# A change to a kernel

A Trainium2 kernel in raw Bass. Each change is traced through the code before it is run; then its result is given, and at the end why.

## The inputs

From the reference program:

~~~python
kernel_name = 'mk_adj_resnorm_d2_adj_r2_3b7705'
~~~

The reference program's inputs, by name, type and shape:

~~~text
x: float32 [4096, 256]
adj: int32 [4096, 4096]
L0_gnn_W_self: float32 [256, 256]
L0_gnn_b_self: float32 [256]
L0_gnn_W_nb: float32 [256, 256]
L0_gnn_b_nb: float32 [256]
L0_gnn_W_comb: float32 [512, 256]
L0_gnn_b_comb: float32 [256]
L1_gnn_WQ: float32 [256, 256]
L1_gnn_WK: float32 [256, 256]
L1_gnn_WV: float32 [256, 256]
L1_gnn_we: float32 [1, 32]
L1_gnn_be: float32 [1]
~~~

## The kernel

This version passes the check below. Parts that the changes do not touch are left out, as marked.

~~~python
from contextlib import ExitStack
import concourse.bass as bass
from concourse import mybir
ALU = mybir.AluOpType
ACT = mybir.ActivationFunctionType
F32 = mybir.dt.float32
F16 = mybir.dt.float16
I32 = mybir.dt.int32
U32 = mybir.dt.uint32
U16 = mybir.dt.uint16
BF16 = mybir.dt.bfloat16
AX_X = mybir.AxisListType.X
AX_XY = mybir.AxisListType.XY
P = 128
N = 4096
D = 256
HEADS = 8
HD = D // HEADS
TILES = N // P
KC = D // P
SCALING = HD ** -0.5
EPS = 1e-5
BIG = 1e30
CHUNKS = 8
CW = N // CHUNKS
SLOTS = 16
EB = 6
EDGES = EB * P
HALF = N // 2
SKIP = 2 * N
GT = 4
GROUPS = TILES // GT
GB = GT * EB
PT = 2
PAIRS = TILES // PT
PB = PT * EB
QW = D + HEADS
KVW = 2 * D
INFO = 2 + SLOTS
class At:
    def __init__(self, i, off, step=2):
        self.i, self.off, self.step = i, off, step
    def lin(self, a, b=0):
        c = a * self.off + b
        return c if self.i is None else self.i * (a * self.step) + c
    def back(self, n):
        return At(self.i, self.off - n, self.step)
def wait(eng, sem, value):
    if not isinstance(value, int) or value > 0:
        eng.wait_ge(sem, value)
def sparse_layer1(nc, g, dr):
    ctx = ExitStack()
    with ctx:
        def sb(name, shape, dt=F32):
            return ctx.enter_context(nc.sbuf_tensor(name, shape, dt))
        def sem(name):
            return ctx.enter_context(nc.semaphore(name))
        bank = g.bank
# ... lines 59 to 64 left out
        top = sb("p1_top", [P, GT, SLOTS])
# ... lines 66 to 71 left out
        sel = sb("p1_sel", [P, GT, EDGES], F16)
        selT = sb("p1_selT", [P, GB, P])
# ... lines 74 to 98 left out
        s_mk, s_key, s_found, s_top = sem("p1_mk_ready"), sem("p1_key_ready"), sem("p1_found_ready"), sem("p1_top_ready")
        s_deg, s_start, s_rstd, s_info, s_sel = sem("p1_deg_ready"), sem("p1_start_ready"), sem("p1_rstd"), sem("p1_info_ready"), sem("p1_sel_ready")
        s_einfo, s_ix, s_colu, s_selT = sem("p1_einfo_ready"), sem("p1_index_steps"), sem("p1_colu_ready"), sem("p1_selT_ready")
# ... lines 102 to 105 left out
        def hold(eng):
            g.hold(eng)
        iota_e = g.iota_e
        def group(a, ahead):
            if a.i is None and not 0 <= a.off + ahead < GROUPS:
                return None
            return a.back(-ahead)
        def steps(eng, step):
            for q in range(3):
                step(eng, At(None, q))
            with eng.Fori(0, (GROUPS - 4) // 2) as i:
                for half in range(2):
                    step(eng, At(i, 3 + half))
            for q in range(GROUPS - 1, GROUPS + 2):
                step(eng, At(None, q))
        with nc.Block() as block:
            def sp_group(sp, a):
                for k in range(GT):
                    wait(sp, s_mk, a.lin(GT, k + 1 - GT))
                    if a.i is not None:
                        hold(sp)
                    sp.dma_start(adjt[:, k, :], dr.adj[bass.ds(a.lin(GT * P, k * P), P), :]).then_inc(s_adj[k], 16)
            @block.sync
            def _(sp):
                sp_group(sp, At(None, 0))
                sp_group(sp, At(None, 1))
                with sp.Fori(1, GROUPS // 2) as i:
                    for half in range(2):
                        sp_group(sp, At(i, half))
            def pool_group(pool, a):
                for k in range(GT):
                    if k == 0:
                        pool.wait_ge(s_colu, a.lin(1, 1))
                    wait(pool, s_agg, a.lin(GT, k + 1 - GT))
                    if a.i is not None:
                        hold(pool)
                    for b in range(EB):
                        pool.indirect_dma_start(out=xg[:, k, b, :], out_offset=None, in_=dr.x,
                                                in_offset=bass.IndirectOffsetOnAxis(ap=colu[:, a.off % 2, k * EB + b:k * EB + b + 1], axis=0),
                                                bounds_check=N - 1, oob_is_err=False).then_inc(s_gather[k], 16)
# ... lines 146 to 161 left out
            def act_mask(act, a, k):
                act.wait_ge(s_adj[k], a.lin(16, 16))
                wait(act, s_key, a.lin(GT, k - 1))
                act.activation(mk[:, k % 2, :], adjt[:, k, :], ACT.Sign).then_inc(s_mk, 1)
            def act_means(act, a):
                for k in range(GT):
                    act.wait_ge(s_agg, a.lin(GT, (k | 1) + 1))
                    if k == 0:
                        act.wait_ge(s_colu, a.lin(1, 1))
                        wait(act, s_x1, a.lin(GT, 0))
                    act.activation(agg[:, k, :], bank[k // 2][:, (k % 2) * D:(k % 2 + 1) * D], ACT.Copy,
                                   scale=rdeg[:, a.off % 2, k:k + 1]).then_inc(s_aggsb, 1)
            def act_operands(act, a, tiles):
                for k in tiles:
                    act.wait_ge(s_T, a.lin(GT, k + 1))
                    wait(act, s_lin, a.lin(GT, k - 1))
                    act.activation(xaT[:, k % 2, :, :].rearrange("p c r -> p (c r)"), bank[2 + k % 2][:, :], ACT.Copy).then_inc(s_Tc, 1)
# ... lines 179 to 202 left out
            def act_selT(act, a):
                for j in range(GB // 8):
                    act.wait_ge(s_selps, a.lin(3, j + 1))
                    act.activation(selT[:, 8 * j:8 * j + 8, :].rearrange("p b r -> p (b r)"), bank[4 + j][:, :].bitcast(F16), ACT.Copy).then_inc(s_selT, 1)
            def act_load_x(act, a):
                act.dma_start(xt[:, a.off % 2, :, :], dr.x.rearrange("(t p) d -> p t d", p=P)[:, bass.ds(a.lin(GT), GT), :]).then_inc(s_x[a.off % 2], 16)
# ... lines 209 to 280 left out
            def pe_starts(pe, a):
                pe.wait_ge(s_deg, a.lin(1, 1))
                pe.matmul(bank[7][:, GB * INFO:GB * INFO + GT], g.below[:, :], deg_h[:, :], start=True, stop=True).then_inc(s_start, 1)
            def pe_info(pe, a):
                pe.wait_ge(s_info, a.lin(1, 1))
                pe.wait_ge(s_sel, a.lin(2, 2))
                for b in range(GB):
                    last = pe.matmul(bank[7][:, b * INFO:(b + 1) * INFO], sel[:, b // EB, (b % EB) * P:(b % EB + 1) * P],
                                     info[:, b // EB, :], start=True, stop=True)
                last.then_inc(s_einfo, 1)
            def pe_selT(pe, a):
                wait(pe, s_qkvc, a.lin(GT, -GT))
                for b in range(GB):
                    last = pe.transpose(bank[4 + b // 8][:, :].bitcast(F16)[:, (b % 8) * P:(b % 8 + 1) * P],
                                        sel[:, b // EB, (b % EB) * P:(b % EB + 1) * P], g.identh[:, :])
                    if b % 8 == 7:
                        last.then_inc(s_selps, 1)
            def pe_sums(pe, a, tiles):
                pe.wait_ge(s_selT, a.lin(3, 3))
                wait(pe, s_y, a.lin(GT, 0))
                for k in tiles:
                    pe.wait_ge(s_gather[k], a.lin(16 * EB, 16 * EB))
                    for b in range(EB):
                        last = pe.matmul(bank[k // 2][:, (k % 2) * D:(k % 2 + 1) * D], selT[:, k * EB + b, :], xg[:, k, b, :],
                                         start=(b == 0), stop=(b == EB - 1))
                    last.then_inc(s_agg, 1)
# ... lines 307 to 321 left out
            def x_count(a):
                return 16 * (a.off // 2 + 1) if a.i is None else a.i * 16 + 16 * (a.off // 2 + 1)
            def pe_linear(pe, a, k):
                pe.wait_ge(s_Tc, a.lin(GT, k + 1))
                reg = bank[k // 2][:, (k % 2) * D:(k % 2 + 1) * D]
                for c in range(2 * KC):
                    pe.matmul(reg, xaT[:, k % 2, c, :], g.w_fused[:, c, :], start=(c == 0), stop=False)
                pe.matmul(reg, g.ones[:, :], g.b_fused[:, :], start=False, stop=True).then_inc(s_lin, 1)
# ... lines 330 to 365 left out
            def _(pe):
                pe_prep(pe)
                steps(pe, pe_step)
                pe.wait_ge(s_flag, 4)
                pe.matmul(bank[7][0:1, 0:1], g.over[:, 3:4], g.ones_col[:, :], start=True, stop=True).then_inc(s_flag, 1)
            def dve_prep(dve):
                for i in range(5):
                    dve.wait_ge(s_wtr, i + 1)
                    dve.tensor_copy(g.w_t[:, i, :, :].rearrange("p c n -> p (c n)"), bank[i][:, :]).then_inc(s_wtc, 1)
                dve.wait_ge(s_fuse, 1)
                for half in range(2):
                    dve.tensor_copy(g.w_fused[:, half * KC:(half + 1) * KC, :].rearrange("p c n -> p (c n)"),
                                    bank[5 + half][:, :]).then_inc(s_fusec, 1)
                dve.tensor_copy(g.b_fused[:, :], bank[7][0:1, 0:D]).then_inc(s_fusec, 1)
                dve.tensor_copy(g.w_en[:, :, :].rearrange("p c h -> p (c h)"), bank[0][:, 0:KC * HEADS]).then_inc(s_fusec, 1)
                dve.tensor_scalar(g.be_row[:, :], g.ones[0:1, 0:HEADS], g.be_col[0:1, :], None, ALU.mult).then_inc(s_fusec, 1)
# ... lines 382 to 412 left out
            def dve_index(dve, a):
# ... lines 414 to 419 left out
                def step(j):
                    dve.wait_ge(s_ix, a.lin(n, j))
# ... lines 422 to 426 left out
                hold(dve)
                dve.tensor_reduce(deg, nz[:, :, :], AX_X, ALU.add).then_inc(s_ix, 1)
                dve_top(dve, a, GT - 1, 1)
                step(2)
                hold(dve)
                dve.tensor_copy(deg_h[:, :], deg).then_inc(s_deg, 1)
                dve.tensor_scalar(deg1[:, :], deg, 1.0, None, ALU.max).then_inc(s_ix, 1)
                dve_top(dve, a, GT - 1, 2)
                dve.wait_ge(s_top, a.lin(3 * GT, 3 * GT))
                dve.tensor_scalar(info[:, :, 2:INFO], top[:, :, :], -(1.0 + HALF), None, ALU.add).then_inc(s_info, 1)
                dve.tensor_scalar(deg_half[:, :], deg, 0.5, None, ALU.subtract).then_inc(s_ix, 1)
                step(3)
                dve.reciprocal(rdeg[:, a.off % 2, :], deg1[:, :])
# ... lines 440 to 458 left out
                dve.tensor_tensor(slotm, g.iota_s[:, :].unsqueeze(1).to_broadcast([P, GB, SLOTS]),
                                  slot_e[:, :].unsqueeze(2).to_broadcast([P, GB, SLOTS]), ALU.is_equal).then_inc(s_ix, 1)
                dve.tensor_scalar(g.shift_all[:, bass.ds(a.lin(GB), GB)], slot_e[:, :], 0.0, SLOTS - 1.0, ALU.max, ALU.min)
                step(6)
                dve.tensor_tensor(cs[:, :, :], slotm, e[:, :, 2:INFO], ALU.mult).then_inc(s_ix, 1)
                step(7)
                dve.tensor_reduce(colr[:, :], cs[:, :, :], AX_X, ALU.add).then_inc(s_ix, 1)
# ... lines 466 to 470 left out
            def dve_tail(dve, a):
# ... lines 472 to 489 left out
                dve.wait_ge(s_rstd, a.lin(1, 1))
                wait(dve, s_x1store, a.lin(16, 0))
                for k in range(GT):
                    dve.tensor_scalar(x1[:, k, :], y[:, k, :], mv[:, k, 0:1], rs[:, 2, k:k + 1], ALU.subtract, ALU.mult).then_inc(s_x1, 1)
            def dve_step(dve, a):
                here, before = group(a, 0), group(a, -2)
# ... lines 496 to 506 left out
            def dve_flag(dve):
# ... lines 508 to 520 left out
                dve.wait_ge(s_flag, 5)
                dve.tensor_scalar(g.flag[:, :], bank[7][0:1, 0:1], 1.0, None, ALU.mult).then_inc(s_flag, 1)
                dve.wait_ge(s_flag, 6)
            @block.vector
            def _(dve):
                dve.wait_ge(s_const, g.N_CONST + 2)
                steps(dve, dve_step)
                dve_flag(dve)
def sparse_layer2(nc, g, dr, m):
    bank = g.bank
    hold = g.hold
    def ring(a, j):
        return (PB // 2 * (a.off % 2) + j) % 4
    def sp_pair(sp, a, load, store):
        if load is not None:
            half = load.off % 2
            wait(sp, m.s_em, load.lin(1, -1))
            hold(sp)
            sp.dma_start(m.qt[:, half, :, :], dr.q.rearrange("(t p) d -> p t d", p=P)[:, bass.ds(load.lin(PT), PT), :]).then_inc(m.s_q[half], 16)
            wait(sp, m.s_res, load.lin(PT, -PT))
            hold(sp)
            sp.dma_start(m.x1t[:, half, :, :], dr.x1.rearrange("(t p) d -> p t d", p=P)[:, bass.ds(load.lin(PT), PT), :]).then_inc(m.s_x1[half], 16)
        if store is not None:
            sp.wait_ge(m.s_out, store.lin(PT, PT))
            hold(sp)
            sp.dma_start(dr.out.rearrange("(t p) d -> p t d", p=P)[:, bass.ds(store.lin(PT), PT), :], m.o_sb[:, :, :]).then_inc(m.s_store, 16)
    def count(a):
        c = 16 * (a.off // 2 + 1)
        return c if a.i is None else a.i * 16 + c
    def pool_gather(pool, a):
        half = a.off % 2
        pool.wait_ge(m.s_colu, a.lin(1, 1))
        wait(pool, m.s_prod, a.lin(PB // 2, -(PB // 2)))
        wait(pool, m.s_vw, a.lin(1, -1))
        hold(pool)
        for b in range(PB):
            pool.indirect_dma_start(out=m.kv[:, half, b, :], out_offset=None, in_=dr.kv,
                                    in_offset=bass.IndirectOffsetOnAxis(ap=m.colu[:, half, b:b + 1], axis=0),
                                    bounds_check=N - 1, oob_is_err=False).then_inc(m.s_gather[half], 16)
    def pool_weigh(pool, a):
        half = a.off % 2
        pool.wait_ge(m.s_w, a.lin(1, 1))
        wait(pool, m.s_o, a.lin(1, 0))
        pool.tensor_tensor(m.vw[:, :, :].rearrange("p b (h d) -> p b h d", d=HD),
                           m.kv[:, half, :, D:KVW].rearrange("p b (h d) -> p b h d", d=HD),
                           m.w[:, :, :].unsqueeze(3).to_broadcast([P, PB, HEADS, HD]), ALU.mult).then_inc(m.s_vw, 1)
    def act_sel(act, a):
        act.wait_ge(m.s_sel, a.lin(2, 2))
        wait(act, m.s_qe, a.lin(PB // 2, 0))
        act.activation(m.sel32[:, :, :], m.sel[:, a.off % 2, :, :], ACT.Copy).then_inc(m.s_sel32, 1)
    def act_selT(act, a):
        for j in range(2):
            act.wait_ge(m.s_selps, a.lin(2, j + 1))
            n = min(8, PB - 8 * j)
            act.activation(m.selT[:, a.off % 2, 8 * j:8 * j + n, :].rearrange("p b r -> p (b r)"),
                           bank[6][:, :].bitcast(F16)[:, 0:n * P], ACT.Copy).then_inc(m.s_selT, 1)
    def act_exp(act, a):
        act.wait_ge(m.s_sm, a.lin(6, 3))
        act.activation(m.att[:, :, :], m.att[:, :, :], ACT.Exp).then_inc(m.s_exp, 1)
    def act_sqrt(act, a):
        act.wait_ge(m.s_ln, a.lin(3, 3))
        act.activation(m.rs[:, 1, :], m.rs[:, 0, :], ACT.Sqrt).then_inc(m.s_sqrt, 1)
    def pe_queries(pe, a):
        half = a.off % 2
        pe.wait_ge(m.s_sel32, a.lin(1, 1))
        pe.wait_ge(m.s_q[half], count(a))
        for j in range(PB // 2):
            wait(pe, m.s_prod, a.lin(PB // 2, j - 3))
            for b in (2 * j, 2 * j + 1):
                last = pe.matmul(bank[ring(a, j)][:, (b % 2) * D:(b % 2 + 1) * D],
                                 m.sel32[:, b // EB, (b % EB) * P:(b % EB + 1) * P], m.qt[:, half, b // EB, 0:D],
                                 start=True, stop=True)
            last.then_inc(m.s_qe, 1)
    def pe_scores(pe, a):
        pe.wait_ge(m.s_rhs, a.lin(1, 1))
        pe.wait_ge(m.s_selT, a.lin(2, 2))
        for t in range(PT):
            for b in range(EB):
                last = pe.matmul(bank[4][:, t * P:(t + 1) * P], m.selT[:, a.off % 2, t * EB + b, :],
                                 m.rhs[:, t * EB + b, :], start=(b == 0), stop=(b == EB - 1))
        last.then_inc(m.s_s, 1)
    def pe_hard(pe, a):
        pe.wait_ge(m.s_hard, a.lin(1, 1))
        for b in range(PB):
            last = pe.matmul(bank[5][:, b * 2 * HEADS:(b + 1) * 2 * HEADS],
                             m.sel[:, a.off % 2, b // EB, (b % EB) * P:(b % EB + 1) * P],
                             m.hard[:, b // EB, :], start=True, stop=True)
        last.then_inc(m.s_hg, 1)
    def pe_selT(pe, a, j):
        pe.wait_ge(m.s_sel, a.lin(2, 2))
        wait(pe, m.s_selT, a.lin(2, j))
        for b in range(8 * j, min(8 * j + 8, PB)):
            last = pe.transpose(bank[6][:, :].bitcast(F16)[:, (b % 8) * P:(b % 8 + 1) * P],
                                m.sel[:, a.off % 2, b // EB, (b % EB) * P:(b % EB + 1) * P], g.identh[:, :])
        last.then_inc(m.s_selps, 1)
    def pe_sum(pe, a):
        pe.wait_ge(m.s_vw, a.lin(1, 1))
        wait(pe, m.s_res, a.lin(PT, 0))
        for t in range(PT):
            for b in range(EB):
                last = pe.matmul(bank[7][:, t * D:(t + 1) * D], m.selT[:, a.off % 2, t * EB + b, :],
                                 m.vw[:, t * EB + b, :], start=(b == 0), stop=(b == EB - 1))
        last.then_inc(m.s_o, 1)
    def dve_lists(dve, a):
        half = a.off % 2
        dve.tensor_copy(m.colu[:, half, :], g.colu_all[:, bass.ds(a.lin(PB), PB)]).then_inc(m.s_colu, 1)
        wait(dve, m.s_selT, a.lin(2, -2))
        hold(dve)
        for k in range(PT):
            last = dve.tensor_scalar(m.sel[:, half, k, :], g.iota_e[:, :], g.start_all[:, bass.ds(a.lin(PT, k), 1)],
                                     g.end_all[:, bass.ds(a.lin(PT, k), 1)], ALU.max, ALU.min)
        last.then_inc(m.s_sel, 1)
        dve.wait_ge(m.s_sel, a.lin(2, 1))
        dve.tensor_tensor(m.sel[:, half, :, :], m.sel[:, half, :, :], g.iota_e[:, :].unsqueeze(1).to_broadcast([P, PT, EDGES]),
                          ALU.is_equal).then_inc(m.s_sel, 1)
    def dve_products(dve, a):
        half = a.off % 2
        dve.wait_ge(m.s_gather[half], gathered(a))
        for j in range(PB // 2):
            dve.wait_ge(m.s_qe, a.lin(PB // 2, j + 1))
            dve.tensor_tensor(m.prod[:, 2 * j:2 * j + 2, :], bank[ring(a, j)][:, :].rearrange("p (b d) -> p b d", d=D),
                              m.kv[:, half, 2 * j:2 * j + 2, 0:D], ALU.mult).then_inc(m.s_prod, 1)
        dve.wait_ge(m.s_prod, a.lin(PB // 2, PB // 2))
        dve.tensor_reduce(m.se[:, :, :], m.prod[:, :, :].rearrange("p b (h d) -> p b h d", d=HD), AX_X, ALU.add).then_inc(m.s_se, 1)
        for k in range(PT):
            deg = g.deg_all[:, bass.ds(a.lin(PT, k), 1)]
            dve.tensor_scalar(m.past[:, 0, k, :], g.iota_s[:, :], deg, -BIG, ALU.is_ge, ALU.mult)
            dve.scalar_tensor_tensor(m.past[:, 1, k, :], g.iota_s[:, :], deg, g.two_to[:, :], ALU.is_lt, ALU.mult).then_inc(m.s_past, 1)
        dve.wait_ge(m.s_se, a.lin(1, 1))
        dve.tensor_tensor(m.rhs[:, :, :].rearrange("p b (h s) -> p b h s", h=HEADS),
                          g.slot_all[:, bass.ds(a.lin(PB), PB), :].unsqueeze(2).to_broadcast([P, PB, HEADS, SLOTS]),
                          m.se[:, :, :].unsqueeze(3).to_broadcast([P, PB, HEADS, SLOTS]), ALU.mult).then_inc(m.s_rhs, 1)
        dve.wait_ge(m.s_past, a.lin(2, 2))
        dve.tensor_tensor(m.em[:, :, :].rearrange("p t (h s) -> p t h s", h=HEADS),
                          m.past[:, 0, :, :].unsqueeze(2).to_broadcast([P, PT, HEADS, SLOTS]),
                          m.qt[:, half, :, D:QW].unsqueeze(3).to_broadcast([P, PT, HEADS, SLOTS]), ALU.add).then_inc(m.s_em, 1)
    def gathered(a):
        c = 16 * PB * (a.off // 2 + 1)
        return c if a.i is None else a.i * (16 * PB) + c
    def dve_softmax(dve, a):
        def by_head(x):
            return x.rearrange("p t (h s) -> p t h s", h=HEADS)
        def over_slots(x):
            return x.unsqueeze(3).to_broadcast([P, PT, HEADS, SLOTS])
        att = by_head(m.att[:, :, :])
        dve.wait_ge(m.s_s, a.lin(1, 1))
        dve.wait_ge(m.s_em, a.lin(1, 1))
        dve.tensor_tensor(m.att[:, :, :], bank[4][:, 0:PT * P].rearrange("p (t n) -> p t n", n=P), m.em[:, :, :], ALU.add).then_inc(m.s_sm, 1)
        dve.wait_ge(m.s_sm, a.lin(6, 1))
        dve.tensor_reduce(m.mx[:, 0, :, :], att, AX_X, ALU.max).then_inc(m.s_sm, 1)
        dve.wait_ge(m.s_sm, a.lin(6, 2))
        dve.tensor_tensor(att, att, over_slots(m.mx[:, 0, :, :]), ALU.subtract).then_inc(m.s_sm, 1)
        dve.wait_ge(m.s_exp, a.lin(1, 1))
        dve.tensor_reduce(m.mx[:, 1, :, :], att, AX_X, ALU.add).then_inc(m.s_sm, 1)
        dve.wait_ge(m.s_sm, a.lin(6, 4))
        dve.reciprocal(m.mx[:, 2, :, :], m.mx[:, 1, :, :]).then_inc(m.s_sm, 1)
        dve.wait_ge(m.s_sm, a.lin(6, 5))
        dve.tensor_tensor(att, att, over_slots(m.mx[:, 2, :, :]), ALU.mult).then_inc(m.s_sm, 1)
        dve.wait_ge(m.s_sm, a.lin(6, 6))
        dve.tensor_reduce(m.mx[:, 3, :, :], att, AX_X, ALU.max).then_inc(m.s_top, 1)
        dve.wait_ge(m.s_top, a.lin(3, 1))
        dve.tensor_tensor(by_head(m.top[:, :, :]), att, over_slots(m.mx[:, 3, :, :]), ALU.is_equal).then_inc(m.s_top, 1)
        dve.wait_ge(m.s_top, a.lin(3, 2))
        dve.tensor_tensor(by_head(m.top[:, :, :]), by_head(m.top[:, :, :]),
                          m.past[:, 1, :, :].unsqueeze(2).to_broadcast([P, PT, HEADS, SLOTS]), ALU.mult).then_inc(m.s_top, 1)
        dve.wait_ge(m.s_top, a.lin(3, 3))
        with nc.allow_low_precision("whole numbers up to 255"):
            dve.tensor_reduce(m.hard[:, :, :], m.top[:, :, :].rearrange("p t (n s) -> p t n s", s=8), AX_X, ALU.add).then_inc(m.s_hard, 1)
    def dve_weights(dve, a):
        dve.wait_ge(m.s_hg, a.lin(1, 1))
        bits = bank[5][:, 0:PB * 2 * HEADS].rearrange("p (b h n) -> p b h n", h=HEADS, n=2)
        dve.tensor_scalar(m.high[:, :, :], bits[:, :, :, 1], 256.0, None, ALU.mult).then_inc(m.s_bits, 1)
        dve.wait_ge(m.s_bits, a.lin(4, 1))
        dve.tensor_tensor(m.code[:, :, :], m.high[:, :, :], bits[:, :, :, 0], ALU.add).then_inc(m.s_bits, 1)
        dve.wait_ge(m.s_bits, a.lin(4, 2))
        dve.tensor_tensor(m.code[:, :, :], m.code[:, :, :],
                          g.shift_all[:, bass.ds(a.lin(PB), PB)].unsqueeze(2).to_broadcast([P, PB, HEADS]),
                          ALU.logical_shift_right).then_inc(m.s_bits, 1)
        dve.wait_ge(m.s_bits, a.lin(4, 3))
        dve.tensor_scalar(m.code[:, :, :], m.code[:, :, :], 1, None, ALU.bitwise_and).then_inc(m.s_bits, 1)
        wait(dve, m.s_vw, a.lin(1, 0))
        dve.wait_ge(m.s_bits, a.lin(4, 4))
        dve.tensor_copy(m.w[:, :, :], m.code[:, :, :]).then_inc(m.s_w, 1)
    def dve_norm(dve, a):
        half = a.off % 2
        dve.wait_ge(m.s_o, a.lin(1, 1))
        dve.wait_ge(m.s_x1[half], count(a))
        wait(dve, m.s_out, a.lin(PT, 0))
        for k in range(PT):
            dve.scalar_tensor_tensor(m.y[:, k, :], bank[7][:, k * D:(k + 1) * D], 1.0 / HEADS, m.x1t[:, half, k, :],
                                     ALU.mult, ALU.add).then_inc(m.s_res, 1)
        dve.wait_ge(m.s_res, a.lin(PT, PT))
        for k in range(PT):
            last = dve.bn_stats(m.stats[:, k, :], m.y[:, k, :])
        last.then_inc(m.s_ln, 1)
        dve.wait_ge(m.s_ln, a.lin(3, 1))
        hold(dve)
        for k in range(PT):
            last = dve.bn_aggr(m.mv[:, k, :], m.stats[:, k, :])
        last.then_inc(m.s_ln, 1)
        dve.wait_ge(m.s_ln, a.lin(3, 2))
        dve.tensor_scalar(m.rs[:, 0, :], m.mv[:, :, 1], EPS, None, ALU.add).then_inc(m.s_ln, 1)
    def dve_apply(dve, a):
        dve.wait_ge(m.s_sqrt, a.lin(1, 1))
        dve.reciprocal(m.rs[:, 2, :], m.rs[:, 1, :]).then_inc(m.s_rstd, 1)
        wait(dve, m.s_store, a.lin(16, 0))
        dve.wait_ge(m.s_rstd, a.lin(1, 1))
        for k in range(PT):
            dve.tensor_scalar(m.o_sb[:, k, :], m.y[:, k, :], m.mv[:, k, 0:1], m.rs[:, 2, k:k + 1], ALU.subtract, ALU.mult).then_inc(m.s_out, 1)
    def steps(eng, body):
        for q in range(2):
            body(eng, At(None, q))
        with eng.Fori(0, (PAIRS - 2) // 2) as i:
            for half in range(2):
                body(eng, At(i, 2 + half))
        for q in range(PAIRS, PAIRS + 2):
            body(eng, At(None, q))
    def there(a, back):
        if a.i is None and not 0 <= a.off - back < PAIRS:
            return None
        return a.back(back)
    def sync(sp):
        def body(sp, a):
            sp_pair(sp, a, there(a, 0), there(a, 2))
        steps(sp, body)
        sp.wait_ge(m.s_store, 16 * PAIRS)
    def gpsimd(pool):
        pool.memset(m.kv[:, :, :, :], 0.0).then_inc(m.s_kvz, 1)
        pool.wait_ge(m.s_kvz, 1)
        pool_gather(pool, At(None, 0))
        def body(pool, a):
            if (b := there(a, 1)) is not None:
                pool_weigh(pool, b)
            if (b := there(a, -1)) is not None:
                pool_gather(pool, b)
# ... lines 756 to 760 left out
        for q in range(PAIRS - 2, PAIRS + 1):
            body(pool, At(None, q))
    def scalar(act):
        act_sel(act, At(None, 0))
        act_selT(act, At(None, 0))
        def body(act, a):
            if (b := there(a, 2)) is not None:
                act_sqrt(act, b)
            if (b := there(a, -1)) is not None:
                act_sel(act, b)
                act_selT(act, b)
            if (b := there(a, 0)) is not None:
                act_exp(act, b)
        for q in range(2):
            body(act, At(None, q))
        with act.Fori(0, (PAIRS - 4) // 2) as i:
            for half in range(2):
                body(act, At(i, 2 + half))
        for q in range(PAIRS - 2, PAIRS + 2):
            body(act, At(None, q))
    def tensor(pe):
        def body(pe, a):
            if (b := there(a, 0)) is not None:
                pe_queries(pe, b)
            if (b := there(a, 1)) is not None:
                pe_sum(pe, b)
            if (b := there(a, -1)) is not None:
                pe_selT(pe, b, 0)
            if (b := there(a, 0)) is not None:
                pe_scores(pe, b)
            if (b := there(a, -1)) is not None:
                pe_selT(pe, b, 1)
            if (b := there(a, 0)) is not None:
                pe_hard(pe, b)
        pe_selT(pe, At(None, 0), 0)
        pe_selT(pe, At(None, 0), 1)
        for q in range(2):
            body(pe, At(None, q))
        with pe.Fori(0, (PAIRS - 4) // 2) as i:
            for half in range(2):
                body(pe, At(i, 2 + half))
        for q in range(PAIRS - 2, PAIRS + 1):
            body(pe, At(None, q))
    def vector(dve):
        dve_lists(dve, At(None, 0))
        def body(dve, a):
            if (b := there(a, 1)) is not None:
                dve_weights(dve, b)
            if (b := there(a, -1)) is not None:
                dve_lists(dve, b)
            if (b := there(a, 2)) is not None:
                dve_norm(dve, b)
            if (b := there(a, 0)) is not None:
                dve_products(dve, b)
            if (b := there(a, 2)) is not None:
                dve_apply(dve, b)
            if (b := there(a, 0)) is not None:
                dve_softmax(dve, b)
        for q in range(3):
            body(dve, At(None, q))
        with dve.Fori(0, (PAIRS - 4) // 2) as i:
            for half in range(2):
                body(dve, At(i, 3 + half))
        for q in range(PAIRS - 1, PAIRS + 2):
            body(dve, At(None, q))
    return dict(sync=sync, gpsimd=gpsimd, scalar=scalar, tensor=tensor, vector=vector)
def dense_layers(nc, g, dr, m):
    def agg_sync(sp):
        sp.dma_start(m.x_all[:, :, :], dr.x.rearrange("(t p) d -> p t d", p=P)).then_inc(m.s_xall, 16)
        with sp.Fori(0, TILES) as t:
            sp.dma_start(m.adjt[:, :], dr.adj[bass.ds(t * P, P), :]).then_inc(m.s_adj, 16)
            sp.wait_ge(m.s_aggs, t + 1)
            g.hold(sp)
            sp.dma_start(dr.agg[bass.ds(t * P, P), :], m.agg_sb[:, :]).then_inc(m.s_aggst, 16)
            sp.wait_ge(m.s_aggst, t * 16 + 16)
            g.hold(sp)
    def agg_vector(dve):
        with dve.Fori(0, TILES) as t:
            dve.wait_ge(m.s_adj, t * 16 + 16)
            dve.tensor_scalar(m.mask[:, :], m.adjt[:, :], 0.0, None, ALU.is_gt).then_inc(m.s_mask, 1)
            dve.wait_ge(m.s_mask, t + 1)
            dve.tensor_reduce(m.deg[:, 0:1], m.mask[:, :], AX_X, ALU.add).then_inc(m.s_deg, 1)
            dve.wait_ge(m.s_deg, t * 3 + 1)
            dve.tensor_scalar(m.deg[:, 1:2], m.deg[:, 0:1], 1.0, None, ALU.max).then_inc(m.s_deg, 1)
            dve.wait_ge(m.s_deg, t * 3 + 2)
            dve.reciprocal(m.deg[:, 2:3], m.deg[:, 1:2]).then_inc(m.s_deg, 1)
            for b in range(4):
                dve.wait_ge(m.s_mT, t * 4 + (b + 1))
# ... lines 849 to 851 left out
            dve.wait_ge(m.s_deg, t * 3 + 3)
            dve.tensor_scalar(m.agg_sb[:, :], g.bank[4][:, 0:D], m.deg[:, 2:3], None, ALU.mult).then_inc(m.s_aggs, 1)
    def agg_tensor(pe):
        pe.wait_ge(m.s_xall, 16)
# ... lines 856 to 904 left out
    def tail_vector(dve):
        with dve.Fori(0, TILES) as t:
# ... lines 907 to 919 left out
            dve.wait_ge(m.s_sq, t * 2 + 2)
            dve.tensor_scalar(m.x1[:, :], m.y[:, :], m.st[:, 6:7], m.st[:, 10:11], ALU.subtract, ALU.mult).then_inc(m.s_x1, 1)
            dve.wait_ge(m.s_x1T, t + 1)
            dve.tensor_copy(m.x1T[:, :, :].rearrange("p c r -> p (c r)"), g.bank[2][:, 0:D]).then_inc(m.s_x1Tc, 1)
# ... lines 924 to 926 left out
    def tail_scalar(act):
        with act.Fori(0, TILES) as t:
            act.wait_ge(m.s_ln, t * 4 + 4)
            act.activation(m.st[:, 9:10], m.st[:, 8:9], ACT.Sqrt).then_inc(m.s_sq, 1)
# ... lines 931 to 1005 left out
    def att_scalar(act):
        with act.Fori(0, HEADS) as h:
            with act.Fori(0, TILES) as t:
                n = h * TILES + t
                act.wait_ge(m.s_smx, n * 6 + 2)
                act.activation(m.sc[:, :], m.sc[:, :], ACT.Exp, bias=m.sm[:, 0:1], accum_out=m.sm[:, 1:2]).then_inc(m.s_exp, 1)
    def fin_sync(sp):
        with sp.Fori(0, TILES) as t:
            sp.dma_start(m.xa[:, 0, :], dr.x1[bass.ds(t * P, P), :]).then_inc(m.s_fl, 16)
            sp.dma_start(m.xa[:, 1, :], dr.att[bass.ds(t * P, P), :]).then_inc(m.s_fl, 16)
            sp.wait_ge(m.s_fy, t + 1)
            g.hold(sp)
            sp.dma_start(dr.out[bass.ds(t * P, P), :], m.x1[:, :]).then_inc(m.s_fst, 16)
            sp.wait_ge(m.s_fst, t * 16 + 16)
            g.hold(sp)
# ... lines 1021 to 1035 left out
    def fin_scalar(act):
        with act.Fori(0, TILES) as t:
            act.wait_ge(m.s_fln, t * 4 + 4)
            act.activation(m.st[:, 9:10], m.st[:, 8:9], ACT.Sqrt).then_inc(m.s_fsq, 1)
    def sync(sp):
        agg_sync(sp)
        tail_sync(sp)
        att_sync(sp)
        fin_sync(sp)
    def tensor(pe):
        agg_tensor(pe)
        tail_tensor(pe)
        att_tensor(pe)
    def vector(dve):
        agg_vector(dve)
        tail_vector(dve)
        att_vector(dve)
        fin_vector(dve)
    def scalar(act):
        tail_scalar(act)
        att_scalar(act)
        fin_scalar(act)
# ... lines 1058 to 1060 left out
def gnn_kernel(nc, x, adj, W_self, b_self, W_nb, b_nb, W_comb, b_comb, WQ, WK, WV, we, be, out):
    ctx = ExitStack()
    with ctx:
        def dram(name, shape):
            return nc.dram_tensor(name, shape, F32, kind="Internal").ap()
# ... lines 1066 to 1069 left out
        dr.agg, dr.qT, dr.kT, dr.v, dr.att = (dram("agg_d", [N, D]), dram("qT_d", [D, N]), dram("kT_d", [D, N]),
                                              dram("v_d", [N, D]), dram("att_d", [N, D]))
        def sb(stack, name, shape, dt=F32):
            return stack.enter_context(nc.sbuf_tensor(name, shape, dt))
        def sem(name):
            return ctx.enter_context(nc.semaphore(name))
# ... lines 1076 to 1078 left out
        g.identh = sb(ctx, "g_identh", [P, P], F16)
        g.two_to = sb(ctx, "g_two_to", [P, SLOTS])
# ... lines 1081 to 1084 left out
        g.iota_s = sb(ctx, "g_iota_s", [P, SLOTS])
# ... lines 1086 to 1097 left out
        g.deg_all = sb(ctx, "g_deg_all", [P, TILES])
# ... lines 1099 to 1106 left out
        g.bank = [ctx.enter_context(nc.psum_tensor(f"bank{i}", [P, 512], F32)) for i in range(8)]
        g.held = {}
        def hold(eng):
            name = str(eng.engine)
            if name not in g.held:
                g.held[name] = ctx.enter_context(nc.semaphore(f"held{len(g.held)}"))
            eng.sem_inc(g.held[name], 1)
        g.hold = hold
        g.N_CONST = 15 + SLOTS
        def constants(pool, s_const):
            pool.memset(g.ident[:, :], 0.0).then_inc(s_const, 1)
            pool.memset(g.identb[:, :], 0.0).then_inc(s_const, 1)
            pool.memset(g.identh[:, :], 0.0).then_inc(s_const, 1)
            for s in range(SLOTS):
                pool.memset(g.two_to[:, s:s + 1], float(1 << (s % 8))).then_inc(s_const, 1)
            pool.memset(g.below[:, :], 1.0).then_inc(s_const, 1)
            pool.memset(g.ones[:, :], 1.0).then_inc(s_const, 1)
            pool.memset(g.ones_col[:, :], 1.0).then_inc(s_const, 1)
            pool.memset(g.we_heads[:, :, :], 0.0).then_inc(s_const, 1)
            pool.wait_ge(s_const, 7 + SLOTS)
            for eye in (g.ident, g.identb, g.identh):
                pool.affine_select(out=eye[:, :], in_=eye[:, :], compare_op=ALU.not_equal, fill=1.0, base=0,
# ... lines 1129 to 1132 left out
            pool.iota(g.iota_e[:, :], [[1, EDGES]], base=0, channel_multiplier=0, **loose).then_inc(s_const, 1)
            pool.iota(g.iota_s[:, :], [[1, SLOTS]], base=0, channel_multiplier=0, **loose).then_inc(s_const, 1)
            pool.iota(g.iota_r1[:, :], [[1, P]], base=1, channel_multiplier=0, **loose).then_inc(s_const, 1)
            pool.iota(g.edge_no[:, :], [[0, GT], [P, EB]], base=0, channel_multiplier=1, **loose).then_inc(s_const, 1)
        g.constants = constants
        sparse_layer1(nc, g, dr)
        m = Names()
        with ExitStack() as stack:
# ... lines 1141 to 1144 left out
            m.vw = sb(stack, "p2_vw", [P, PB, D])
            m.sel = sb(stack, "p2_sel", [P, 2, PT, EDGES], F16)
            m.sel32 = sb(stack, "p2_sel32", [P, PT, EDGES])
            m.selT = sb(stack, "p2_selT", [P, 2, PB, P])
            m.prod = sb(stack, "p2_prod", [P, PB, D])
            m.se = sb(stack, "p2_se", [P, PB, HEADS])
            m.rhs = sb(stack, "p2_rhs", [P, PB, P])
            m.past = sb(stack, "p2_past", [P, 2, PT, SLOTS])
            m.em = sb(stack, "p2_em", [P, PT, P])
            m.att = sb(stack, "p2_att", [P, PT, P])
            m.mx = sb(stack, "p2_mx", [P, 4, PT, HEADS])
            m.top = sb(stack, "p2_top", [P, PT, P])
            m.hard = sb(stack, "p2_hard", [P, PT, 2 * HEADS], F16)
            m.high = sb(stack, "p2_high", [P, PB, HEADS])
# ... lines 1159 to 1166 left out
        m.s_res = sem("p2_res")
# ... lines 1168 to 1172 left out
        m.s_vw = sem("p2_vw")
        m.s_w = sem("p2_w")
        m.s_o = sem("p2_o")
        m.s_sel = sem("p2_sel")
        m.s_sel32 = sem("p2_sel32")
        m.s_selT = sem("p2_selT")
# ... lines 1179 to 1188 left out
        m.s_past = sem("p2_past")
        m.s_top = sem("p2_top")
        m.s_bits = sem("p2_bits")
        m.s_selps = sem("p2_selps")
        m.s_rstd = sem("p2_rstd")
        m.s_q, m.s_x1, m.s_gather = ([ctx.enter_context(nc.semaphore(f"p2_{n}{half}")) for half in range(2)]
# ... lines 1195 to 1243 left out
        d.s_o = sem("d_o")
# ... lines 1245 to 1262 left out
            def either(eng, part):
                over = eng.value_load(g.flag[0:1, 0:1], min_val=0, max_val=3)
                with eng.If(over > 0):
                    if slow[part] is not None:
                        slow[part](eng)
                with eng.Else():
                    fast[part](eng)
            @block.sync
            def _(sp):
                either(sp, "sync")
            @block.gpsimd
            def _(pool):
                either(pool, "gpsimd")
            @block.scalar
            def _(act):
                either(act, "scalar")
            @block.tensor
            def _(pe):
                either(pe, "tensor")
            @block.vector
            def _(dve):
                either(dve, "vector")
_INS = ['x', 'adj', 'L0_gnn_W_self', 'L0_gnn_b_self', 'L0_gnn_W_nb', 'L0_gnn_b_nb', 'L0_gnn_W_comb', 'L0_gnn_b_comb',
        'L1_gnn_WQ', 'L1_gnn_WK', 'L1_gnn_WV', 'L1_gnn_we', 'L1_gnn_be']
def kernel(**inputs):
# ... lines 1288 to 1293 left out
    for name in _INS:
        a = _np.ascontiguousarray(inputs[name])
        arrays[f"in_{name}"] = a
        args.append(nc.dram_tensor(f"in_{name}", a.shape, _mybir.dt.from_np(a.dtype), kind="ExternalInput").ap())
    args.append(nc.dram_tensor("out_0", (N, D), _mybir.dt.float32, kind="ExternalOutput").ap())
# ... lines 1299 to 1301 left out
~~~

## The check

Each version is built for the chip and then run in the instruction-level simulator with its race detector on. The run must end, and the outputs must be finite and agree with the reference within bounds. A version can fail by a data race, a semaphore race, a deadlock, NaN or inf, wrong values, a read of memory that it has not written, or a refusal by the build. The simulator fills memory that was never written with NaN and refuses most reads of bytes that still belong to an earlier tile.

## Change 1, to the kernel above

~~~diff
--- before.py
+++ after.py
@@ -560,7 +560,7 @@
     def pool_weigh(pool, a):
         half = a.off % 2
         pool.wait_ge(m.s_w, a.lin(1, 1))
-        wait(pool, m.s_o, a.lin(1, 0))
+        wait(pool, m.s_o, a.lin(PT, 0))
         pool.tensor_tensor(m.vw[:, :, :].rearrange("p b (h d) -> p b h d", d=HD),
                            m.kv[:, half, :, D:KVW].rearrange("p b (h d) -> p b h d", d=HD),
                            m.w[:, :, :].unsqueeze(3).to_broadcast([P, PB, HEADS, HD]), ALU.mult).then_inc(m.s_vw, 1)
@@ -613,17 +613,19 @@
             last = pe.transpose(bank[6][:, :].bitcast(F16)[:, (b % 8) * P:(b % 8 + 1) * P],
                                 m.sel[:, a.off % 2, b // EB, (b % EB) * P:(b % EB + 1) * P], g.identh[:, :])
         last.then_inc(m.s_selps, 1)
-    def pe_sum(pe, a):
+    def pe_sum(pe, a, tiles):
         pe.wait_ge(m.s_vw, a.lin(1, 1))
         wait(pe, m.s_res, a.lin(PT, 0))
-        for t in range(PT):
+        for t in tiles:
             for b in range(EB):
                 last = pe.matmul(bank[7][:, t * D:(t + 1) * D], m.selT[:, a.off % 2, t * EB + b, :],
                                  m.vw[:, t * EB + b, :], start=(b == 0), stop=(b == EB - 1))
-        last.then_inc(m.s_o, 1)
-    def dve_lists(dve, a):
+            last.then_inc(m.s_o, 1)
+    def dve_indices(dve, a):
         half = a.off % 2
         dve.tensor_copy(m.colu[:, half, :], g.colu_all[:, bass.ds(a.lin(PB), PB)]).then_inc(m.s_colu, 1)
+    def dve_sel(dve, a):
+        half = a.off % 2
         wait(dve, m.s_selT, a.lin(2, -2))
         hold(dve)
         for k in range(PT):
@@ -642,26 +644,21 @@
                               m.kv[:, half, 2 * j:2 * j + 2, 0:D], ALU.mult).then_inc(m.s_prod, 1)
         dve.wait_ge(m.s_prod, a.lin(PB // 2, PB // 2))
         dve.tensor_reduce(m.se[:, :, :], m.prod[:, :, :].rearrange("p b (h d) -> p b h d", d=HD), AX_X, ALU.add).then_inc(m.s_se, 1)
-        for k in range(PT):
-            deg = g.deg_all[:, bass.ds(a.lin(PT, k), 1)]
-            dve.tensor_scalar(m.past[:, 0, k, :], g.iota_s[:, :], deg, -BIG, ALU.is_ge, ALU.mult)
-            dve.scalar_tensor_tensor(m.past[:, 1, k, :], g.iota_s[:, :], deg, g.two_to[:, :], ALU.is_lt, ALU.mult).then_inc(m.s_past, 1)
         dve.wait_ge(m.s_se, a.lin(1, 1))
         dve.tensor_tensor(m.rhs[:, :, :].rearrange("p b (h s) -> p b h s", h=HEADS),
                           g.slot_all[:, bass.ds(a.lin(PB), PB), :].unsqueeze(2).to_broadcast([P, PB, HEADS, SLOTS]),
                           m.se[:, :, :].unsqueeze(3).to_broadcast([P, PB, HEADS, SLOTS]), ALU.mult).then_inc(m.s_rhs, 1)
-        dve.wait_ge(m.s_past, a.lin(2, 2))
         dve.tensor_tensor(m.em[:, :, :].rearrange("p t (h s) -> p t h s", h=HEADS),
-                          m.past[:, 0, :, :].unsqueeze(2).to_broadcast([P, PT, HEADS, SLOTS]),
+                          m.past[:, bass.ds(a.lin(PT), PT), :].unsqueeze(2).to_broadcast([P, PT, HEADS, SLOTS]),
                           m.qt[:, half, :, D:QW].unsqueeze(3).to_broadcast([P, PT, HEADS, SLOTS]), ALU.add).then_inc(m.s_em, 1)
     def gathered(a):
         c = 16 * PB * (a.off // 2 + 1)
         return c if a.i is None else a.i * (16 * PB) + c
-    def dve_softmax(dve, a):
-        def by_head(x):
-            return x.rearrange("p t (h s) -> p t h s", h=HEADS)
-        def over_slots(x):
-            return x.unsqueeze(3).to_broadcast([P, PT, HEADS, SLOTS])
+    def by_head(x):
+        return x.rearrange("p t (h s) -> p t h s", h=HEADS)
+    def over_slots(x):
+        return x.unsqueeze(3).to_broadcast([P, PT, HEADS, SLOTS])
+    def dve_exponent(dve, a):
         att = by_head(m.att[:, :, :])
         dve.wait_ge(m.s_s, a.lin(1, 1))
         dve.wait_ge(m.s_em, a.lin(1, 1))
@@ -670,6 +667,8 @@
         dve.tensor_reduce(m.mx[:, 0, :, :], att, AX_X, ALU.max).then_inc(m.s_sm, 1)
         dve.wait_ge(m.s_sm, a.lin(6, 2))
         dve.tensor_tensor(att, att, over_slots(m.mx[:, 0, :, :]), ALU.subtract).then_inc(m.s_sm, 1)
+    def dve_choice(dve, a):
+        att = by_head(m.att[:, :, :])
         dve.wait_ge(m.s_exp, a.lin(1, 1))
         dve.tensor_reduce(m.mx[:, 1, :, :], att, AX_X, ALU.add).then_inc(m.s_sm, 1)
         dve.wait_ge(m.s_sm, a.lin(6, 4))
@@ -681,8 +680,8 @@
         dve.wait_ge(m.s_top, a.lin(3, 1))
         dve.tensor_tensor(by_head(m.top[:, :, :]), att, over_slots(m.mx[:, 3, :, :]), ALU.is_equal).then_inc(m.s_top, 1)
         dve.wait_ge(m.s_top, a.lin(3, 2))
-        dve.tensor_tensor(by_head(m.top[:, :, :]), by_head(m.top[:, :, :]),
-                          m.past[:, 1, :, :].unsqueeze(2).to_broadcast([P, PT, HEADS, SLOTS]), ALU.mult).then_inc(m.s_top, 1)
+        slots = m.top[:, :, :].rearrange("p t (h s) -> p (t h) s", s=SLOTS)
+        dve.tensor_tensor(slots, slots, g.two_to[:, :].unsqueeze(1).to_broadcast([P, PT * HEADS, SLOTS]), ALU.mult).then_inc(m.s_top, 1)
         dve.wait_ge(m.s_top, a.lin(3, 3))
         with nc.allow_low_precision("whole numbers up to 255"):
             dve.tensor_reduce(m.hard[:, :, :], m.top[:, :, :].rearrange("p t (n s) -> p t n s", s=8), AX_X, ALU.add).then_inc(m.s_hard, 1)
@@ -703,7 +702,7 @@
         dve.tensor_copy(m.w[:, :, :], m.code[:, :, :]).then_inc(m.s_w, 1)
     def dve_norm(dve, a):
         half = a.off % 2
-        dve.wait_ge(m.s_o, a.lin(1, 1))
+        dve.wait_ge(m.s_o, a.lin(PT, PT))
         dve.wait_ge(m.s_x1[half], count(a))
         wait(dve, m.s_out, a.lin(PT, 0))
         for k in range(PT):
@@ -764,13 +763,13 @@
         act_sel(act, At(None, 0))
         act_selT(act, At(None, 0))
         def body(act, a):
-            if (b := there(a, 2)) is not None:
-                act_sqrt(act, b)
+            if (b := there(a, 0)) is not None:
+                act_exp(act, b)
             if (b := there(a, -1)) is not None:
                 act_sel(act, b)
                 act_selT(act, b)
-            if (b := there(a, 0)) is not None:
-                act_exp(act, b)
+            if (b := there(a, 2)) is not None:
+                act_sqrt(act, b)
         for q in range(2):
             body(act, At(None, q))
         with act.Fori(0, (PAIRS - 4) // 2) as i:
@@ -780,20 +779,23 @@
             body(act, At(None, q))
     def tensor(pe):
         def body(pe, a):
+            if (b := there(a, 1)) is not None:
+                pe_sum(pe, b, (0,))
             if (b := there(a, 0)) is not None:
-                pe_queries(pe, b)
-            if (b := there(a, 1)) is not None:
-                pe_sum(pe, b)
+                pe_scores(pe, b)
             if (b := there(a, -1)) is not None:
                 pe_selT(pe, b, 0)
-            if (b := there(a, 0)) is not None:
-                pe_scores(pe, b)
+            if (b := there(a, 1)) is not None:
+                pe_sum(pe, b, (1,))
             if (b := there(a, -1)) is not None:
                 pe_selT(pe, b, 1)
             if (b := there(a, 0)) is not None:
                 pe_hard(pe, b)
+            if (b := there(a, -1)) is not None:
+                pe_queries(pe, b)
         pe_selT(pe, At(None, 0), 0)
         pe_selT(pe, At(None, 0), 1)
+        pe_queries(pe, At(None, 0))
         for q in range(2):
             body(pe, At(None, q))
         with pe.Fori(0, (PAIRS - 4) // 2) as i:
@@ -802,26 +804,37 @@
         for q in range(PAIRS - 2, PAIRS + 1):
             body(pe, At(None, q))
     def vector(dve):
-        dve_lists(dve, At(None, 0))
+        dve.tensor_tensor(m.past[:, :, :], g.iota_s[:, :].unsqueeze(1).to_broadcast([P, TILES, SLOTS]),
+                          g.deg_all[:, :].unsqueeze(2).to_broadcast([P, TILES, SLOTS]), ALU.is_ge).then_inc(m.s_past, 1)
+        dve_indices(dve, At(None, 0))
+        dve_indices(dve, At(None, 1))
+        dve_sel(dve, At(None, 0))
+        dve.wait_ge(m.s_past, 1)
+        dve.tensor_scalar(m.past[:, :, :], m.past[:, :, :], -BIG, None, ALU.mult).then_inc(m.s_past, 1)
+        dve.wait_ge(m.s_past, 2)
         def body(dve, a):
-            if (b := there(a, 1)) is not None:
-                dve_weights(dve, b)
+            if (b := there(a, 0)) is not None:
+                dve_products(dve, b)
             if (b := there(a, -1)) is not None:
-                dve_lists(dve, b)
+                dve_sel(dve, b)
+            if (b := there(a, 0)) is not None:
+                dve_exponent(dve, b)
             if (b := there(a, 2)) is not None:
                 dve_norm(dve, b)
             if (b := there(a, 0)) is not None:
-                dve_products(dve, b)
+                dve_choice(dve, b)
             if (b := there(a, 2)) is not None:
                 dve_apply(dve, b)
+            if (b := there(a, -2)) is not None:
+                dve_indices(dve, b)
             if (b := there(a, 0)) is not None:
-                dve_softmax(dve, b)
+                dve_weights(dve, b)
         for q in range(3):
             body(dve, At(None, q))
-        with dve.Fori(0, (PAIRS - 4) // 2) as i:
+        with dve.Fori(0, (PAIRS - 5) // 2) as i:
             for half in range(2):
                 body(dve, At(i, 3 + half))
-        for q in range(PAIRS - 1, PAIRS + 2):
+        for q in range(3 + (PAIRS - 5) // 2 * 2, PAIRS + 2):
             body(dve, At(None, q))
     return dict(sync=sync, gpsimd=gpsimd, scalar=scalar, tensor=tensor, vector=vector)
 def dense_layers(nc, g, dr, m):
@@ -1149,7 +1162,7 @@
             m.prod = sb(stack, "p2_prod", [P, PB, D])
             m.se = sb(stack, "p2_se", [P, PB, HEADS])
             m.rhs = sb(stack, "p2_rhs", [P, PB, P])
-            m.past = sb(stack, "p2_past", [P, 2, PT, SLOTS])
+            m.past = sb(stack, "p2_past", [P, TILES, SLOTS])
             m.em = sb(stack, "p2_em", [P, PT, P])
             m.att = sb(stack, "p2_att", [P, PT, P])
             m.mx = sb(stack, "p2_mx", [P, 4, PT, HEADS])
~~~

### Trace

1. The diff, in order:
- `pool_weigh`: the wait on `m.s_o` becomes `a.lin(PT, 0)`.
- `pe_sum(pe, a, tiles)`: one `s_o` increment per tile; touches bank 7, `m.selT`, `m.vw`.
- `dve_lists` splits into `dve_indices` (`m.colu`) and `dve_sel` (`m.sel`).
- `dve_products` loses the `past` computation; `m.em` reads `m.past[:, bass.ds(a.lin(PT), PT), :]`.
- `dve_softmax` splits into `dve_exponent` and `dve_choice`; `m.top` is multiplied by `g.two_to`.
- `dve_norm` waits `s_o` at `a.lin(PT, PT)`.
- ACT body: exp, sel and selT, sqrt. PE body: sum tile 0, scores, selT 0, sum tile 1, selT 1, hard, queries of the next pair. DVE body: products, sel, exponent, norm, choice, apply, indices, weights.
- The DVE loop is `(PAIRS - 5) // 2`; `m.past` becomes `[P, TILES, SLOTS]`.

2. Counts of `s_o`. Each pair now adds PT = 2. `dve_norm` for pair 0 needs 2, for pair 7 needs 16, for pair 15 needs 32. `pool_weigh` for pair 1 needs 2, so both tiles of pair 0 have read `m.vw`. These agree.

3. Loop cover on DVE. PAIRS is 16, so q = 0..2 is unrolled, the loop makes 5 trips of 2 from 3 to 12, and the tail is 13 to 17. In the loop the furthest `dve_indices` is for 12 + 2 = 14, within range; the tail at q = 13 does 15 and `there` stops the rest.

4. `m.past`. The first op writes the comparison and raises `s_past` to 1; the scaling waits for 1 and raises it to 2; `dve.wait_ge(m.s_past, 2)` precedes every `m.em` read. The shape is 32 x 16 fp32, 2 KiB per partition against 256 bytes, a small growth. `g.deg_all` is written in partly omitted layer-1 code. Dropping the mask from `m.top` leaves past slots at exp(-BIG) = 0 when a row has an edge, so they do not equal the maximum. A row without edges selects no slot through any edge.

5. `m.colu` is double buffered. Does `dve_indices` for pair 2, in body 0, overwrite offsets that the gather of pair 0 still reads? `dve.wait_ge(m.s_gather[half], gathered(a))` in products of pair 0 needs 192 = 12 x 16, the full count of the gather, and comes first on DVE. The Trainium skill's page on DMA says only the full increment means the data has landed; that closes this.

6. `m.sel` for pair q + 1 overwrites the half used by pair q - 1. Its transposes are covered by `wait(dve, m.s_selT, a.lin(2, -2))`, and `pe_hard` of q - 1 by the `s_hg` wait in `dve_weights` of q - 1, now in body q - 1. `m.sel32` of q + 1 waits `s_qe` at 6(q + 1), so queries of q are done.

7. The query banks. `pe_queries` of pair 0 in the prologue waits `s_prod` only from j = 4 (value 1), and DVE reaches products of pair 0 with its gather, whose index copy is in the DVE prologue. No cycle there; a bank is reused four products later and `j - 3` covers that.

8. `m.selT` is also double buffered: pairs q - 1 and q + 1 share a half. Previously the whole `pe_sum` of q - 1 stood before `pe_selT(pe, b, 0)` on PE. Now tile 1 stands after it. Question: can ACT overwrite what tile 1 still reads?
Body q = 1: PE issues sum of pair 0 tile 0 (blocks 0..5 of half 0), scores of pair 1, `pe_selT` of pair 2 part 0, whose last transpose raises `s_selps` to 5, then sum of pair 0 tile 1, which reads `m.selT[:, 0, 6..11, :]`.
ACT in body 1: `act_selT` of pair 2 at j = 0 does `act.wait_ge(m.s_selps, a.lin(2, j + 1))`, which is 5, and with `n = min(8, PB - 8 * j)` = 8 writes `m.selT[:, 0, 0:8, :]`. Blocks 6 and 7 are in both sets.

9. What could order them? ACT's earlier waits in body 1 are `s_sm` 9 for exp, `s_sel` 6 and `s_qe` 12 for `act_sel`. `s_sm` comes from exponent of pair 1, which follows scores of pair 1; `s_qe` 12 comes from queries of pair 1 in PE body 0. All of these precede tile 1 on PE. Tile 1 signals only `s_o`, which Pool and DVE wait on, not this copy. The PSUM page of the Trainium skill says matmuls complete in program order, so count 5 covers work issued before that transpose, but not matmuls issued after it. The read of blocks 6 and 7 and the ACT write are therefore unordered. This is a write-after-read race. In practice ACT may come later, through exp, but no wait requires it.

10. The bank-7 wait. In PE body 2, sum of pair 1 tile 0 waits `s_res` at `a.lin(PT, 0)` = 2, raised only by `dve_norm` of pair 0. That is in DVE body 2, now after `dve_exponent` of pair 2, which waits `s_s` at 3. The third `s_s` comes from scores of pair 2, placed on PE after that same sum. PE waits for DVE and DVE for PE: a cycle, certain on the layer-2 fast path. Before the change the norm stood ahead of products, so this wait was met.

11. Which comes first? On DVE, the racing ACT copy of step 8 needs nothing later than exponent of pair 1 and `sel` of pair 2, both in DVE body 1. Queries of pair 2 are also needed before DVE gets through products in body 2, and they need `sel32` of pair 2. So the race pair lies in body 1 and executes before the stall of body 2 closes. Pool and SP show nothing earlier: the query load of pair 2 needs only `s_em` of 1. The Pool steady loop is partly left out and is not relied on.

12. Weighing: two faults stand. The unordered `m.selT` blocks 6 and 7 are reached in body 1 on every schedule, and the `s_res`/`s_s` cycle stops the run in body 2. With the race detector on, the race is expected to be met first; a detector that reports only at the end, or judges by actual overlap, would show the hang instead.

Verdict before the run: it fails with a data race (chance of passing: 2 in 100).

### Result

The version failed with a data race.

~~~text
RaceCondition: Single-core race (core 0)
WRITE(p2_selT) without proper synchronization with prior op READ(p2_selT) which is PE instruction #1361, but this WRITE is only synchronized with PE instructions through #1360.
Prior Instruction I-4662 :  PE Matmult wait:S[p2_vw]>=1 out=[dt.float32@bank7_set+256:[[512, 128], [1, 256]]] in=[dt.float32@p2_vw_set+1536:[[3072, 128], [1, 256]], dt.float32@p2_selT_set+768:[[3072, 128], [1, 128]]] start_tensor_calc=True stop_tensor_calc=False tile_size=(128, 128) tile_position=(0, 0) 
Current Instruction I-4189 : ACT Activation wait:S[p2_selps]>=5 out=[dt.float32@p2_selT_set:[[3072, 128], [1, 1024]]] in=[dt.float16@bank6_set:[[1024, 128], [1, 1024]], 0, 1, 0] func=ActivationFunctionType.Copy  update:S[p2_selT]++1
~~~

## Trying a fix

Steps 8 and 9 found this: I-4662 reads `p2_selT_set+768`, block 6, for pair 0's tile 1; I-4189, released by `S[p2_selps]>=5`, writes 1024 columns. Both sums must precede `pe_selT(pe, b, 0)`; `pe_scores` must precede both, or step 10's cycle follows.

~~~diff
--- before.py
+++ after.py
@@ -780,12 +780,11 @@
     def tensor(pe):
         def body(pe, a):
+            if (b := there(a, 0)) is not None:
+                pe_scores(pe, b)
             if (b := there(a, 1)) is not None:
                 pe_sum(pe, b, (0,))
-            if (b := there(a, 0)) is not None:
-                pe_scores(pe, b)
+                pe_sum(pe, b, (1,))
             if (b := there(a, -1)) is not None:
                 pe_selT(pe, b, 0)
-            if (b := there(a, 1)) is not None:
-                pe_sum(pe, b, (1,))
             if (b := there(a, -1)) is not None:
                 pe_selT(pe, b, 1)
~~~

Count 5 of `s_selps` now follows both sums of pair 0 on PE, so the copy waits for their reads. With `pe_scores` first, `dve_exponent` of pair 2 can finish and `dve_norm` of pair 0 can raise `s_res` before the sums of pair 1 need it. All counts and buffer sizes stay. The remaining risk is a fault in later bodies or left-out lines that the early stop hid; the traced waits show no further cycle. Chance of passing: 88 in 100.

The patched version passed the check.

The run confirms that the reordered queue passes with both sums ahead of part 0's transposes; it does not test the earlier `pe_scores` alone, and no chip ran it. The patch cures, giving up tile 1's place between the transposes. "must precede" is too strong, twice: `act_selT` could wait for `s_o` at `a.lin(PT, -PT)`, and `dve_norm` could stand before `dve_exponent`.

## Why change 1 failed

A signal attached to a matmul or transpose on PE covers the matmuls and transposes issued before it and nothing issued after it; the first half rests on matmuls completing in program order, from the Trainium skill's PSUM page. Before the change the whole `pe_sum` stood ahead of the transposes that release the copy. No wait orders the two accesses on a chip either; whether values would change is not shown.

The trace in hindsight. The forecast before the first run was right: steps 8 and 9 decided it. The result settles step 12's doubt about how the checker reports: the race came before any hang. Step 10's cycle was never run by itself. The patched version removes it by putting `pe_scores` ahead of the sums, so its pass agrees with step 10 but does not prove it.

Step 11 left the Pool loop open, as partly omitted.

To carry over. When reads of a reused buffer move behind the signal that frees it, compare the blocks that the signal releases with the blocks still to be read after it, and look for another wait that orders the overlap.
